# A change to a kernel

A Trainium2 kernel in Tile. Each change is traced through the code before it is run; then its result is given, and at the end why.

## The reference

~~~python
import numpy as np
import jax
import jax.numpy as jnp
def _softmax(x, axis=-1):
    return jax.nn.softmax(x, axis=axis)
def _gelu(x):
    return jax.nn.gelu(x, approximate=True)
def _silu(x):
    return jax.nn.silu(x)
def _sigmoid(x):
    return jax.nn.sigmoid(x)
def _layernorm(x, axis=-1, eps=1e-05):
    m = jnp.mean(x, axis=axis, keepdims=True)
    v = jnp.var(x, axis=axis, keepdims=True)
    return (x - m) / jnp.sqrt(v + eps)
def _scatter_add(tgt, idx, src, axis=0):
    return tgt.at[idx].add(src)
def _segment_sum(src, seg, n):
    return jax.ops.segment_sum(src, seg, n)
kernel_name = 'mk_seq_preln_d1_jaxref_r2_0b256b'
def setup_inputs(seed: int=0):
    np.random.seed(seed)
    _w = jnp.asarray
    def _L0_attn_setup():
        import jax, jax.numpy as jnp
        import numpy as np
        D_MODEL = 512
        D_STATE = 16
        DT_RANK = 64
        DT_MIN, DT_MAX = (0.001, 0.1)
        def _s6(x, A_log, D, x_proj_w, dt_proj_w, dt_proj_b):
            A = -jnp.exp(A_log)
            xp = jnp.einsum('bld,ed->ble', x, x_proj_w)
            d_rank = xp[..., :DT_RANK]
            Bm = xp[..., DT_RANK:DT_RANK + D_STATE]
            Cm = xp[..., DT_RANK + D_STATE:]
            delta = jax.nn.softplus(jnp.einsum('blr,dr->bld', d_rank, dt_proj_w) + dt_proj_b)
            deltaA = jnp.exp(jnp.einsum('bld,dn->bldn', delta, A))
            deltaB_u = jnp.einsum('bld,bln,bld->bldn', delta, Bm, x)
            def step(h, inp):
                dA_t, dBu_t, C_t = inp
                h = dA_t * h + dBu_t
                y = jnp.einsum('bdn,bn->bd', h, C_t)
                return (h, y)
            b, l, d = x.shape
            h0 = jnp.zeros((b, d, D_STATE), x.dtype)
            _, ys = jax.lax.scan(step, h0, (deltaA.transpose(1, 0, 2, 3), deltaB_u.transpose(1, 0, 2, 3), Cm.transpose(1, 0, 2)))
            y = ys.transpose(1, 0, 2) + x * D
            return y
        key = jax.random.key(seed)
        ks = jax.random.split(key, 6)
        x = jax.random.normal(ks[0], (2, 1024, D_MODEL), jnp.float32)
        A_log = jax.random.normal(ks[1], (D_MODEL, D_STATE), jnp.float32)
        D = jax.random.normal(ks[2], (D_MODEL,), jnp.float32)
        x_proj_w = jax.random.normal(ks[3], (DT_RANK + 2 * D_STATE, D_MODEL), jnp.float32) * D_MODEL ** (-0.5)
        dt_init_std = DT_RANK ** (-0.5)
        dt_proj_w = jax.random.uniform(ks[4], (D_MODEL, DT_RANK), jnp.float32, -dt_init_std, dt_init_std)
        dt = jnp.exp(jax.random.uniform(ks[5], (D_MODEL,), jnp.float32) * (np.log(DT_MAX) - np.log(DT_MIN)) + np.log(DT_MIN))
        dt_proj_b = dt + jnp.log(-jnp.expm1(-dt))
        return {'x': x, 'A_log': A_log, 'D': D, 'x_proj_w': x_proj_w, 'dt_proj_w': dt_proj_w, 'dt_proj_b': dt_proj_b}
    _L0_attn_in = _L0_attn_setup()
    def _L0_ffn_setup():
        import jax, jax.numpy as jnp
        import numpy as np
        B, S, IN, OUT = (4, 4096, 512, 512)
        EPS = 1e-06
        def _xla_quantized_matmul(x2d, weight_q, weight_scale):
            amax = jnp.max(jnp.abs(x2d), axis=-1, keepdims=True)
            x_scale = jnp.maximum(amax, EPS) / 127.0
            x_q = jnp.clip(jnp.round(x2d / x_scale), -128, 127).astype(jnp.int8)
            acc = jax.lax.dot_general(x_q, weight_q, (((1,), (1,)), ((), ())), preferred_element_type=jnp.int32)
            return acc.astype(jnp.float32) * x_scale * weight_scale[None, :]
        key = jax.random.key(seed)
        k1, k2, k3, k4 = jax.random.split(key, 4)
        x = jax.random.normal(k1, (B, S, IN), dtype=jnp.float32)
        weight_q = jax.random.randint(k2, (OUT, IN), -128, 128, dtype=jnp.int32).astype(jnp.int8)
        weight_scale = jax.random.uniform(k3, (OUT,), dtype=jnp.float32, minval=0.001, maxval=0.01)
        bias = jax.random.normal(k4, (OUT,), dtype=jnp.float32) * 0.01
        return {'x': x, 'weight_q': weight_q, 'weight_scale': weight_scale, 'bias': bias}
    _L0_ffn_in = _L0_ffn_setup()
    _d = {'L0_attn_x': _L0_attn_in['x'], 'L0_attn_A_log': _L0_attn_in['A_log'], 'L0_attn_D': _L0_attn_in['D'], 'L0_attn_x_proj_w': _L0_attn_in['x_proj_w'], 'L0_attn_dt_proj_w': _L0_attn_in['dt_proj_w'], 'L0_attn_dt_proj_b': _L0_attn_in['dt_proj_b'], 'L0_ffn_weight_q': _L0_ffn_in['weight_q'], 'L0_ffn_weight_scale': _L0_ffn_in['weight_scale'], 'L0_ffn_bias': _L0_ffn_in['bias']}
    _x0 = _d['L0_attn_x']
    _d['L0_attn_x'] = jax.random.normal(jax.random.fold_in(jax.random.key(seed), 1), (8, 2048, 512), dtype=_x0.dtype)
    del _x0
    return _d
def reference(L0_attn_x, L0_attn_A_log, L0_attn_D, L0_attn_x_proj_w, L0_attn_dt_proj_w, L0_attn_dt_proj_b, L0_ffn_weight_q, L0_ffn_weight_scale, L0_ffn_bias):
    def _L0_attn_ref(x, A_log, D, x_proj_w, dt_proj_w, dt_proj_b):
        import jax, jax.numpy as jnp
        import numpy as np
        D_MODEL = 512
        D_STATE = 16
        DT_RANK = 64
        DT_MIN, DT_MAX = (0.001, 0.1)
        def _s6(x, A_log, D, x_proj_w, dt_proj_w, dt_proj_b):
            A = -jnp.exp(A_log)
            xp = jnp.einsum('bld,ed->ble', x, x_proj_w)
            d_rank = xp[..., :DT_RANK]
            Bm = xp[..., DT_RANK:DT_RANK + D_STATE]
            Cm = xp[..., DT_RANK + D_STATE:]
            delta = jax.nn.softplus(jnp.einsum('blr,dr->bld', d_rank, dt_proj_w) + dt_proj_b)
            deltaA = jnp.exp(jnp.einsum('bld,dn->bldn', delta, A))
            deltaB_u = jnp.einsum('bld,bln,bld->bldn', delta, Bm, x)
            def step(h, inp):
                dA_t, dBu_t, C_t = inp
                h = dA_t * h + dBu_t
                y = jnp.einsum('bdn,bn->bd', h, C_t)
                return (h, y)
            b, l, d = x.shape
            h0 = jnp.zeros((b, d, D_STATE), x.dtype)
            _, ys = jax.lax.scan(step, h0, (deltaA.transpose(1, 0, 2, 3), deltaB_u.transpose(1, 0, 2, 3), Cm.transpose(1, 0, 2)))
            y = ys.transpose(1, 0, 2) + x * D
            return y
        return _s6(x, A_log, D, x_proj_w, dt_proj_w, dt_proj_b)
    def _L0_ffn_ref(x, weight_q, weight_scale, bias):
        import jax, jax.numpy as jnp
        import numpy as np
        B, S, IN, OUT = (4, 4096, 512, 512)
        EPS = 1e-06
        def _xla_quantized_matmul(x2d, weight_q, weight_scale):
            amax = jnp.max(jnp.abs(x2d), axis=-1, keepdims=True)
            x_scale = jnp.maximum(amax, EPS) / 127.0
            x_q = jnp.clip(jnp.round(x2d / x_scale), -128, 127).astype(jnp.int8)
            acc = jax.lax.dot_general(x_q, weight_q, (((1,), (1,)), ((), ())), preferred_element_type=jnp.int32)
            return acc.astype(jnp.float32) * x_scale * weight_scale[None, :]
        orig_shape = x.shape
        x2d = x.reshape(-1, orig_shape[-1])
        out = _xla_quantized_matmul(x2d, weight_q, weight_scale)
        out = out.reshape(*orig_shape[:-1], out.shape[-1])
        out = out + bias
        return out
    x = L0_attn_x
    x = x + _L0_attn_ref(_layernorm(x, axis=-1), L0_attn_A_log, L0_attn_D, L0_attn_x_proj_w, L0_attn_dt_proj_w, L0_attn_dt_proj_b)
    x = x + _L0_ffn_ref(_layernorm(x, axis=-1), L0_ffn_weight_q, L0_ffn_weight_scale, L0_ffn_bias)
    return x
_drawn_inputs = setup_inputs
def setup_inputs(seed=0):
    import zlib
    import numpy as np
    out = dict(_drawn_inputs(seed))
    spreads = {}
    factors = {'L0_ffn_bias': 62.251}
    for name, (base, spread) in spreads.items():
        noise = np.random.default_rng([zlib.crc32(name.encode()), seed]).standard_normal(out[name].shape)
        drawn = base * np.exp(spread * noise) if base else spread * noise
        out[name] = jnp.asarray(drawn.astype(out[name].dtype))
    for name, factor in factors.items():
        out[name] = (out[name] * factor).astype(out[name].dtype)
    return out
~~~

## The kernel

This version passes the check below.

~~~python
from contextlib import ExitStack
import concourse.bass as bass
import concourse.tile as tile
from concourse import mybir
from concourse.bass import ds, ts
from concourse.masks import make_identity
from concourse._compat import with_exitstack
F32 = mybir.dt.float32
BF16 = mybir.dt.bfloat16
I8 = mybir.dt.int8
I32 = mybir.dt.int32
AF = mybir.ActivationFunctionType
ALU = mybir.AluOpType
AX = mybir.AxisListType
P = 128
T = 512
LN_EPS = 1e-05
Q_EPS = 1e-06
ROUND = 12582912.0
@with_exitstack
def kernel_body(
    ctx: ExitStack,
    tc: tile.TileContext,
    x: bass.AP,
    a_log: bass.AP,
    d_skip: bass.AP,
    xproj_t: bass.AP,
    dtproj_t: bass.AP,
    dt_b: bass.AP,
    wq_t: bass.AP,
    w_scale: bass.AP,
    bias: bass.AP,
    out: bass.AP,
):
    nc = tc.nc
    B, L, DM = x.shape
    N = a_log.shape[1]
    R = dtproj_t.shape[0]
    E = xproj_t.shape[1]
    OUT = w_scale.shape[0]
    ND = DM // P
    NT = T // P
    G = 4
    NG = N // G
    NPAIR = N // 2
    CPB = L // T
    NCHUNK = B * CPB
    assert OUT == T == DM
    xf = x.flatten_outer_dims().rearrange("(k c p) d -> k p c d", p=P, c=NT)
    of = out.flatten_outer_dims()
    const = ctx.enter_context(tc.tile_pool(name="const", bufs=1))
    xpool = ctx.enter_context(tc.tile_pool(name="xp", bufs=3))
    chan = ctx.enter_context(tc.tile_pool(name="chan", bufs=6))
    bcp = ctx.enter_context(tc.tile_pool(name="bc", bufs=NG))
    work = ctx.enter_context(tc.tile_pool(name="work", bufs=2))
    small = ctx.enter_context(tc.tile_pool(name="small", bufs=4))
    dram = ctx.enter_context(tc.tile_pool(name="dram", bufs=2, space=bass.MemoryType.DRAM))
    ps_y = ctx.enter_context(tc.tile_pool(name="ps_y", bufs=2, space=bass.MemoryType.PSUM))
    ps_a = ctx.enter_context(tc.tile_pool(name="ps_a", bufs=2, space=bass.MemoryType.PSUM))
    ps_h = ctx.enter_context(tc.tile_pool(name="ps_h", bufs=1, space=bass.MemoryType.PSUM))
    ps_m = ctx.enter_context(tc.tile_pool(name="ps_m", bufs=2, space=bass.MemoryType.PSUM))
    nc.scalar.preload_act_table_set("natural_log_exp_and_others")
    x_tiles = {}
    def load_x(k):
        xt = xpool.tile([P, NT, DM], F32, tag="x", name=f"x_{k}")
        nc.sync.dma_start(out=xt, in_=xf[k])
        x_tiles[k] = xt
    load_x(0)
    xproj_sb = const.tile([P, ND, E], F32, name="xproj_sb")
    nc.scalar.dma_start(out=xproj_sb, in_=xproj_t.rearrange("(c p) e -> p c e", p=P))
    dtproj_sb = const.tile([R, DM], F32, name="dtproj_sb")
    nc.scalar.dma_start(out=dtproj_sb, in_=dtproj_t)
    dtb_sb = const.tile([P, ND], F32, name="dtb_sb")
    nc.scalar.dma_start(out=dtb_sb, in_=dt_b.rearrange("(c p) -> p c", p=P))
    dsk_sb = const.tile([P, ND], F32, name="dsk_sb")
    nc.scalar.dma_start(out=dsk_sb, in_=d_skip.rearrange("(c p) -> p c", p=P))
    alog_sb = const.tile([P, ND, N], F32, name="alog_sb")
    nc.scalar.dma_start(out=alog_sb, in_=a_log.rearrange("(c p) n -> p c n", p=P))
    wq_i32 = const.tile([P, ND, OUT // 4], I32, name="wq_i32")
    nc.scalar.dma_start(out=wq_i32, in_=wq_t.rearrange("(c p) o -> p c o", p=P))
    ws_b = const.tile([P, OUT], F32, name="ws_b")
    nc.scalar.dma_start(out=ws_b, in_=w_scale.partition_broadcast(P))
    bias_b = const.tile([P, OUT], F32, name="bias_b")
    nc.scalar.dma_start(out=bias_b, in_=bias.partition_broadcast(P))
    ident = const.tile([P, P], F32, name="ident")
    make_identity(nc, ident)
    ident_h = const.tile([P, P], BF16, name="ident_h")
    nc.vector.tensor_copy(ident_h, ident)
    nhalf = const.tile([P, NT], F32, name="nhalf")
    nc.gpsimd.memset(nhalf, -0.5)
    a_exp = const.tile([P, ND, N], F32, name="a_exp")
    nc.scalar.activation(a_exp, alog_sb, AF.Exp)
    a_neg = const.tile([P, ND, N], F32, name="a_neg")
    nc.vector.tensor_scalar(a_neg, a_exp, -1.0, None, ALU.mult)
    diag_d = const.tile([P, ND, P], F32, name="diag_d")
    for d in range(ND):
        nc.vector.tensor_scalar(diag_d[:, d, :], ident, dsk_sb[:, d : d + 1], None, ALU.mult)
    wq_sb = const.tile([P, ND, OUT], BF16, name="wq_sb")
    nc.vector.tensor_copy(wq_sb, wq_i32.bitcast(I8))
    state = const.tile([P, ND, N], F32, name="state")
    def layernorm_stats(src, n, name):
        mv = small.tile([P, n, 2], F32, tag=f"mv{n}", name=f"mv_{name}")
        for i in range(n):
            st = small.tile([P, 6], F32, tag="st", name=f"st_{name}_{i}")
            nc.vector.bn_stats(st, src(i))
            nc.vector.bn_aggr(mv[:, i, :], st)
        ve = small.tile([P, n], F32, tag=f"ve{n}", name=f"ve_{name}")
        nc.gpsimd.tensor_scalar(ve, mv[:, :, 1], LN_EPS, None, ALU.add)
        rstd = small.tile([P, n], F32, tag=f"rstd{n}", name=f"rstd_{name}")
        nc.gpsimd.tensor_tensor(rstd, ve, nhalf[:, :n], ALU.pow)
        return mv, rstd
    xn_t, delta, du = {}, {}, {}
    bts, cts = {}, {}
    def prep(k):
        xt = x_tiles[k]
        mv, rstd = layernorm_stats(lambda i: xt[:, i, :], NT, f"a{k}")
        yield
        xn = []
        for i in range(NT):
            t = work.tile([P, DM], F32, tag="xn", bufs=NT, name=f"xn_{k}_{i}")
            nc.vector.tensor_scalar(
                t, xt[:, i, :], mv[:, i, 0:1], rstd[:, i : i + 1], ALU.subtract, ALU.mult
            )
            xn.append(t)
            if i % 2:
                yield
        for d in range(ND):
            pt = ps_m.tile([P, T], F32, tag="ps", name=f"pxn_{k}_{d}")
            for i in range(NT):
                nc.tensor.transpose(pt[:, ts(i, P)], xn[i][:, ts(d, P)], ident)
            t = chan.tile([P, T], F32, tag="xnT", bufs=5, name=f"xnT_{k}_{d}")
            nc.scalar.copy(t, pt)
            xn_t[k, d] = t
            yield
        pp = ps_m.tile([P, T], F32, tag="ps", name=f"pxp_{k}")
        for d in range(ND):
            nc.tensor.matmul(
                pp[:E], lhsT=xproj_sb[:, d, :], rhs=xn_t[k, d], start=(d == 0), stop=(d == ND - 1)
            )
        xp = work.tile([P, T], F32, tag="xproj", name=f"xp_{k}")
        nc.scalar.copy(xp[:E], pp[:E])
        bc = dram.tile([2 * N, T], F32, tag="bc", name=f"bc_{k}")
        nc.sync.dma_start(out=bc, in_=xp[R:E])
        for g in range(NG):
            for at, to, tag in ((0, bts, "b"), (N, cts, "c")):
                t = bcp.tile([P, G, T], F32, tag=tag, name=f"{tag}_{k}_{g}")
                nc.sync.dma_start(out=t, in_=bc[ds(at + g * G, G), :].partition_broadcast(P))
                to[k, g] = t
        yield
        for d in range(ND):
            pd = ps_m.tile([P, T], F32, tag="ps", name=f"pdt_{k}_{d}")
            nc.tensor.matmul(
                pd, lhsT=dtproj_sb[:, ts(d, P)], rhs=xp[:R], start=True, stop=True
            )
            b = dtb_sb[:, d : d + 1]
            e = work.tile([P, T], F32, tag="sp_e", name=f"e_{k}_{d}")
            nc.scalar.activation(e, pd, AF.Abs, bias=b)
            r = work.tile([P, T], F32, tag="sp_r", name=f"r_{k}_{d}")
            nc.scalar.activation(r, pd, AF.Relu, bias=b)
            nc.scalar.activation(e, e, AF.Exp, scale=-1.0)
            w = work.tile([P, T], F32, tag="sp_w", name=f"w_{k}_{d}")
            nc.scalar.activation(w, e, AF.Copy, bias=1.0)
            c = work.tile([P, T], F32, tag="sp_c", bufs=1, name=f"c_{k}_{d}")
            nc.scalar.activation(c, w, AF.Copy, bias=-1.0)
            nc.gpsimd.tensor_tensor(c, e, c, ALU.subtract)
            nc.scalar.activation(w, w, AF.Ln)
            nc.gpsimd.tensor_tensor(w, w, c, ALU.add)
            dl = chan.tile([P, T], F32, tag="delta", name=f"delta_{k}_{d}")
            nc.gpsimd.tensor_tensor(dl, w, r, ALU.add)
            u = chan.tile([P, T], F32, tag="du", name=f"du_{k}_{d}")
            nc.gpsimd.tensor_tensor(u, dl, xn_t[k, d], ALU.mult)
            delta[k, d], du[k, d] = dl, u
            yield
    y_sb = {}
    def post(k):
        xt = x_tiles.pop(k)
        for i in range(NT):
            py = ps_m.tile([P, T], F32, tag="ps", name=f"py_{k}_{i}")
            for d in range(ND):
                nc.tensor.transpose(py[:, ts(d, P)], y_sb[k, d][:, ts(i, P)], ident)
            nc.vector.tensor_tensor(xt[:, i, :], py, xt[:, i, :], ALU.add)
            yield
        for i in range(NT):
            x1 = xt[:, i, :]
            mv, rstd = layernorm_stats(lambda _: x1, 1, f"f{k}_{i}")
            z = work.tile([P, DM], F32, tag="z", name=f"z_{k}_{i}")
            nc.vector.tensor_scalar(z, x1, mv[:, 0, 0:1], rstd, ALU.subtract, ALU.mult)
            nc.gpsimd.tensor_tensor(x1, x1, bias_b, ALU.add)
            yield
            am = small.tile([P, 1], F32, tag="am", name=f"am_{k}_{i}")
            nc.vector.tensor_reduce(am, z, AX.X, ALU.max, apply_absolute_value=True)
            xs = small.tile([P, 1], F32, tag="xs", name=f"xs_{k}_{i}")
            nc.vector.tensor_scalar(xs, am, Q_EPS, 1.0 / 127.0, ALU.max, ALU.mult)
            rs = small.tile([P, 1], F32, tag="rs", name=f"rs_{k}_{i}")
            nc.vector.reciprocal(rs, xs)
            nc.vector.tensor_scalar(z, z, rs, ROUND, ALU.mult, ALU.add)
            nc.vector.tensor_scalar(z, z, ROUND - 128.0, ROUND + 127.0, ALU.max, ALU.min)
            q = work.tile([P, DM], BF16, tag="q", name=f"q_{k}_{i}")
            nc.scalar.activation(q, z, AF.Copy, bias=-ROUND)
            yield
            pq = ps_m.tile([P, ND, P], BF16, tag="ps", name=f"pq_{k}_{i}")
            for d in range(ND):
                nc.tensor.transpose(pq[:, d, :], q[:, ts(d, P)], ident_h)
            qt = work.tile([P, ND, P], BF16, tag="qT", name=f"qT_{k}_{i}")
            nc.scalar.copy(qt, pq)
            po = ps_m.tile([P, OUT], F32, tag="ps", name=f"po_{k}_{i}")
            for d in range(ND):
                nc.tensor.matmul(
                    po, lhsT=qt[:, d, :], rhs=wq_sb[:, d, :], start=(d == 0), stop=(d == ND - 1)
                )
            o = work.tile([P, OUT], F32, tag="o", name=f"o_{k}_{i}")
            nc.vector.scalar_tensor_tensor(o, po, xs, ws_b, ALU.mult, ALU.mult)
            nc.gpsimd.tensor_tensor(o, o, x1, ALU.add)
            nc.sync.dma_start(out=of[ds(k * T + i * P, P), :], in_=o)
            yield
    def scan_unit(k, d, p, py):
        first, last = k % CPB == 0, k % CPB == CPB - 1
        g, j = divmod(2 * p, G)
        dl = delta[k, d]
        da = []
        for i in range(2):
            t = ps_a.tile([P, T], F32, tag="da", name=f"da_{k}_{d}_{p}_{i}")
            n = 2 * p + i
            nc.scalar.activation(t, dl, AF.Exp, scale=a_neg[:, d, n : n + 1])
            da.append(t)
        db = work.tile([P, 2, T], F32, tag="db", name=f"db_{k}_{d}_{p}")
        nc.gpsimd.tensor_tensor(
            db, bts[k, g][:, j : j + 2, :], du[k, d].unsqueeze(1).to_broadcast([P, 2, T]), ALU.mult
        )
        h = ps_h.tile([P, 2, T], F32, tag="h", name=f"h_{k}_{d}_{p}")
        for i in range(2):
            n = 2 * p + i
            nc.vector.tensor_tensor_scan(
                h[:, i, :],
                da[i],
                db[:, i, :],
                0.0 if first else state[:, d, n : n + 1],
                ALU.mult,
                ALU.add,
            )
        if not last:
            nc.vector.tensor_copy(state[:, d, 2 * p : 2 * p + 2], h[:, :, T - 1])
        hc = work.tile([P, 2, T], F32, tag="hc", name=f"hc_{k}_{d}_{p}")
        nc.vector.tensor_tensor(hc, h, cts[k, g][:, j : j + 2, :], ALU.mult)
        for i in range(2):
            nc.tensor.matmul(
                py, lhsT=ident, rhs=hc[:, i, :], start=False, stop=(2 * p + i == N - 1)
            )
    for _ in prep(0):
        pass
    if NCHUNK > 1:
        load_x(1)
    before = iter(())
    for k in range(NCHUNK):
        ahead = prep(k + 1) if k + 1 < NCHUNK else iter(())
        unit = 0
        for d in range(ND):
            py = ps_y.tile([P, T], F32, tag="y", name=f"psy_{k}_{d}")
            nc.tensor.matmul(py, lhsT=diag_d[:, d, :], rhs=xn_t.pop((k, d)), start=True, stop=False)
            for p in range(NPAIR):
                scan_unit(k, d, p, py)
                if next(before, 0) == 0 or unit % 2:
                    next(ahead, 0)
                unit += 1
            t = work.tile([P, T], F32, tag="y", bufs=ND + 1, name=f"y_{k}_{d}")
            nc.scalar.copy(t, py)
            y_sb[k, d] = t
            if d == ND // 2 - 1:
                for _ in before:
                    pass
                if k + 2 < NCHUNK:
                    load_x(k + 2)
        for _ in ahead:
            pass
        before = post(k)
    for _ in before:
        pass
_OUT = "out_0_dram"
def kernel(
    L0_attn_x,
    L0_attn_A_log,
    L0_attn_D,
    L0_attn_x_proj_w,
    L0_attn_dt_proj_w,
    L0_attn_dt_proj_b,
    L0_ffn_weight_q,
    L0_ffn_weight_scale,
    L0_ffn_bias,
):
    import numpy as _np
    import concourse.bacc as _bacc
    from concourse.bass_utils import run_bass_kernel_spmd as _run
    given = {
        "x": _np.asarray(L0_attn_x),
        "a_log": _np.asarray(L0_attn_A_log),
        "d_skip": _np.asarray(L0_attn_D),
        "xproj_t": _np.asarray(L0_attn_x_proj_w).T,
        "dtproj_t": _np.asarray(L0_attn_dt_proj_w).T,
        "dt_b": _np.asarray(L0_attn_dt_proj_b),
        "wq_t": _np.ascontiguousarray(_np.asarray(L0_ffn_weight_q).T).view(_np.int32),
        "w_scale": _np.asarray(L0_ffn_weight_scale),
        "bias": _np.asarray(L0_ffn_bias),
    }
    nc = _bacc.Bacc("TRN2", target_bir_lowering=False, num_devices=1)
    arrays, args = {}, []
    for name, a in given.items():
        a = _np.ascontiguousarray(a)
        arrays[f"in_{name}_dram"] = a
        args.append(
            nc.dram_tensor(
                f"in_{name}_dram", a.shape, mybir.dt.from_np(a.dtype), kind="ExternalInput"
            ).ap()
        )
    shape = given["x"].shape
    args.append(nc.dram_tensor(_OUT, shape, F32, kind="ExternalOutput").ap())
    with tile.TileContext(nc) as tc:
        kernel_body(tc, *args)
    r = _run(nc, [arrays], core_ids=[0])
    return r.results[0][_OUT]
~~~

## The check

Each version is built for the chip and then run in the instruction-level simulator with its race detector on. The run must end, and the outputs must be finite and agree with the reference within bounds. A version can fail by a data race, a semaphore race, a deadlock, NaN or inf, wrong values, a read of memory that it has not written, or a refusal by the build. The simulator fills memory that was never written with NaN and refuses most reads of bytes that still belong to an earlier tile. Tile gives a tile its slot at its first write; tiles of one tag take their slots in the order in which the code first writes them, while other ready work may be reordered; a deadlock over slots is found when the kernel is built.

## Change 1, to the kernel above

~~~diff
--- before.py
+++ after.py
@@ -49,21 +49,20 @@
     xf = x.flatten_outer_dims().rearrange("(k c p) d -> k p c d", p=P, c=NT)
     of = out.flatten_outer_dims()
     const = ctx.enter_context(tc.tile_pool(name="const", bufs=1))
-    xpool = ctx.enter_context(tc.tile_pool(name="xp", bufs=3))
-    chan = ctx.enter_context(tc.tile_pool(name="chan", bufs=6))
-    bcp = ctx.enter_context(tc.tile_pool(name="bc", bufs=NG))
+    xpool = ctx.enter_context(tc.tile_pool(name="xp", bufs=4))
+    chan = ctx.enter_context(tc.tile_pool(name="chan", bufs=2))
+    bcp = ctx.enter_context(tc.tile_pool(name="bc", bufs=4))
     work = ctx.enter_context(tc.tile_pool(name="work", bufs=2))
-    small = ctx.enter_context(tc.tile_pool(name="small", bufs=4))
+    small = ctx.enter_context(tc.tile_pool(name="small", bufs=6))
     dram = ctx.enter_context(tc.tile_pool(name="dram", bufs=2, space=bass.MemoryType.DRAM))
-    ps_y = ctx.enter_context(tc.tile_pool(name="ps_y", bufs=2, space=bass.MemoryType.PSUM))
-    ps_a = ctx.enter_context(tc.tile_pool(name="ps_a", bufs=2, space=bass.MemoryType.PSUM))
-    ps_h = ctx.enter_context(tc.tile_pool(name="ps_h", bufs=1, space=bass.MemoryType.PSUM))
+    ps_y = ctx.enter_context(tc.tile_pool(name="ps_y", bufs=1, space=bass.MemoryType.PSUM))
+    ps_b = ctx.enter_context(tc.tile_pool(name="ps_b", bufs=2, space=bass.MemoryType.PSUM))
     ps_m = ctx.enter_context(tc.tile_pool(name="ps_m", bufs=2, space=bass.MemoryType.PSUM))
-    nc.scalar.preload_act_table_set("natural_log_exp_and_others")
+    pin = tc.keep_in_program_order
     x_tiles = {}
     def load_x(k):
         xt = xpool.tile([P, NT, DM], F32, tag="x", name=f"x_{k}")
-        nc.sync.dma_start(out=xt, in_=xf[k])
+        pin(nc.sync.dma_start(out=xt, in_=xf[k]))
         x_tiles[k] = xt
     load_x(0)
     xproj_sb = const.tile([P, ND, E], F32, name="xproj_sb")
@@ -84,8 +83,6 @@
     nc.scalar.dma_start(out=bias_b, in_=bias.partition_broadcast(P))
     ident = const.tile([P, P], F32, name="ident")
     make_identity(nc, ident)
-    ident_h = const.tile([P, P], BF16, name="ident_h")
-    nc.vector.tensor_copy(ident_h, ident)
     nhalf = const.tile([P, NT], F32, name="nhalf")
     nc.gpsimd.memset(nhalf, -0.5)
     a_exp = const.tile([P, ND, N], F32, name="a_exp")
@@ -97,184 +94,339 @@
         nc.vector.tensor_scalar(diag_d[:, d, :], ident, dsk_sb[:, d : d + 1], None, ALU.mult)
     wq_sb = const.tile([P, ND, OUT], BF16, name="wq_sb")
     nc.vector.tensor_copy(wq_sb, wq_i32.bitcast(I8))
-    state = const.tile([P, ND, N], F32, name="state")
-    def layernorm_stats(src, n, name):
-        mv = small.tile([P, n, 2], F32, tag=f"mv{n}", name=f"mv_{name}")
-        for i in range(n):
-            st = small.tile([P, 6], F32, tag="st", name=f"st_{name}_{i}")
-            nc.vector.bn_stats(st, src(i))
-            nc.vector.bn_aggr(mv[:, i, :], st)
-        ve = small.tile([P, n], F32, tag=f"ve{n}", name=f"ve_{name}")
-        nc.gpsimd.tensor_scalar(ve, mv[:, :, 1], LN_EPS, None, ALU.add)
-        rstd = small.tile([P, n], F32, tag=f"rstd{n}", name=f"rstd_{name}")
-        nc.gpsimd.tensor_tensor(rstd, ve, nhalf[:, :n], ALU.pow)
-        return mv, rstd
-    xn_t, delta, du = {}, {}, {}
-    bts, cts = {}, {}
+    state = [const.tile([P, ND], F32, name=f"state_{n}") for n in range(N)]
+    SLOTS = N * ND
+    xn, xn_t, delta, b_t = {}, {}, {}, {}
+    cts, bcs = {}, {}
+    mvs, nmrs, rstds, zs, xss, rss, qts = {}, {}, {}, {}, {}, {}, {}
+    das, pbs, bts, hs, hcs, ys = {}, {}, {}, {}, {}, {}
+    def stats(key, i, n, src):
+        if i == 0:
+            mvs[key] = small.tile([P, n, 2], F32, tag=f"mv{n}", name=f"mv_{key}")
+        st = small.tile([P, 6], F32, tag="st", name=f"st_{key}_{i}")
+        pin(nc.vector.bn_stats(st, src))
+        pin(nc.vector.bn_aggr(mvs[key][:, i, :], st))
+    def rstd_of(key, n):
+        ve = small.tile([P, n], F32, tag=f"ve{n}", name=f"ve_{key}")
+        pin(nc.gpsimd.tensor_scalar(ve, mvs[key][:, :, 1], LN_EPS, None, ALU.add))
+        rstd = small.tile([P, n], F32, tag=f"rstd{n}", name=f"rstd_{key}")
+        pin(nc.gpsimd.tensor_tensor(rstd, ve, nhalf[:, :n], ALU.pow))
+        rstds[key] = rstd
+    def nmr_of(key, n):
+        nmr = small.tile([P, n], F32, tag=f"nmr{n}", name=f"nmr_{key}")
+        pin(
+            nc.vector.scalar_tensor_tensor(
+                nmr, mvs.pop(key)[:, :, 0], -1.0, rstds[key], ALU.mult, ALU.mult
+            )
+        )
+        nmrs[key] = nmr
+    def misc(name):
+        return ps_m.tile([P, T], F32, tag="ps", name=name)
     def prep(k):
+        key = f"a{k}"
+        st = {}
+        def norm(i):
+            if i == 0:
+                xn[k] = chan.tile([P, NT, DM], F32, tag="xn", name=f"xn_{k}")
+            pin(
+                nc.scalar.activation(
+                    xn[k][:, i, :],
+                    x_tiles[k][:, i, :],
+                    AF.Identity,
+                    bias=nmrs[key][:, i : i + 1],
+                    scale=rstds[key][:, i : i + 1],
+                )
+            )
+        def xnt_pe(d):
+            pt = misc(f"pxn_{k}_{d}")
+            for i in range(NT):
+                pin(nc.tensor.transpose(pt[:, ts(i, P)], xn[k][:, i, ts(d, P)], ident))
+            st["pt", d] = pt
+        def xnt_act(d):
+            t = chan.tile([P, T], F32, tag="xnT", bufs=5, name=f"xnT_{k}_{d}")
+            pin(nc.scalar.copy(t, st.pop(("pt", d))))
+            xn_t[k, d] = t
+        def xp_pe(d):
+            if d == 0:
+                st["pp"] = misc(f"pxp_{k}")
+            pin(
+                nc.tensor.matmul(
+                    st["pp"][:E],
+                    lhsT=xproj_sb[:, d, :],
+                    rhs=xn_t[k, d],
+                    start=(d == 0),
+                    stop=(d == ND - 1),
+                )
+            )
+        def xp_act():
+            xp = work.tile([P, T], F32, tag="xproj", bufs=1, name=f"xp_{k}")
+            pin(nc.scalar.copy(xp[:E], st.pop("pp")[:E]))
+            st["xp"] = xp
+            bc = dram.tile([N, T], F32, tag="bc", name=f"bc_{k}")
+            pin(nc.sync.dma_start(out=bc, in_=xp[R + N : E]))
+            bcs[k] = bc
+        def bt_pe():
+            pt = misc(f"pbt_{k}")
+            for i in range(NT):
+                pin(
+                    nc.tensor.transpose(
+                        pt[:, ds(i * E, E)], st["xp"][:E, ts(i, P)], ident[:E, :E]
+                    )
+                )
+            st["pbt"] = pt
+        def bt_act():
+            t = chan.tile([P, NT, N], F32, tag="BT", name=f"BT_{k}")
+            pin(
+                nc.scalar.copy(
+                    t, st.pop("pbt")[:, : NT * E].rearrange("p (i e) -> p i e", e=E)[:, :, R : R + N]
+                )
+            )
+            b_t[k] = t
+        def dt_pe(d):
+            pd = misc(f"pdt_{k}_{d}")
+            pin(
+                nc.tensor.matmul(
+                    pd, lhsT=dtproj_sb[:, ts(d, P)], rhs=st["xp"][:R], start=True, stop=True
+                )
+            )
+            st["pd", d] = pd
+        def softplus(d):
+            if d == 0:
+                delta[k] = chan.tile([P, ND, T], F32, tag="delta", name=f"delta_{k}")
+            pin(
+                nc.scalar.activation(
+                    delta[k][:, d, :], st.pop(("pd", d)), AF.Softplus, bias=dtb_sb[:, d : d + 1]
+                )
+            )
+        def softpluses():
+            softplus(0)
+            dt_pe(2)
+            softplus(1)
+            dt_pe(3)
+            softplus(2)
+            softplus(3)
+        def dlt_pe(i):
+            pt = misc(f"pdl_{k}_{i}")
+            for d in range(ND):
+                pin(nc.tensor.transpose(pt[:, ts(d, P)], delta[k][:, d, ts(i, P)], ident))
+            st["pdl", i] = pt
+        def du(i):
+            t = xn[k][:, i, :]
+            pin(nc.vector.tensor_tensor(t, st.pop(("pdl", i)), t, ALU.mult))
+        steps = []
+        for i in range(NT):
+            steps.append((i, lambda i=i: stats(key, i, NT, x_tiles[k][:, i, :])))
+        steps.append((3, lambda: rstd_of(key, NT)))
+        steps.append((9, lambda: nmr_of(key, NT)))
+        for i in range(NT):
+            steps.append((10 + i, lambda i=i: norm(i)))
+            steps.append((14 + 2 * i, lambda i=i: xnt_pe(i)))
+            steps.append((15 + 2 * i, lambda i=i: xnt_act(i)))
+            steps.append((22 + i, lambda i=i: xp_pe(i)))
+        steps.append((26, xp_act))
+        steps.append((28, bt_pe))
+        steps.append((29, bt_act))
+        steps.append((30, lambda: dt_pe(0)))
+        steps.append((31, lambda: dt_pe(1)))
+        steps.append((32, softpluses))
+        for i in range(NT):
+            steps.append((35 + 2 * i, lambda i=i: dlt_pe(i)))
+            steps.append((36 + 2 * i, lambda i=i: du(i)))
+        return steps
+    def post(k):
         xt = x_tiles[k]
-        mv, rstd = layernorm_stats(lambda i: xt[:, i, :], NT, f"a{k}")
-        yield
-        xn = []
-        for i in range(NT):
-            t = work.tile([P, DM], F32, tag="xn", bufs=NT, name=f"xn_{k}_{i}")
-            nc.vector.tensor_scalar(
-                t, xt[:, i, :], mv[:, i, 0:1], rstd[:, i : i + 1], ALU.subtract, ALU.mult
-            )
-            xn.append(t)
-            if i % 2:
-                yield
-        for d in range(ND):
-            pt = ps_m.tile([P, T], F32, tag="ps", name=f"pxn_{k}_{d}")
-            for i in range(NT):
-                nc.tensor.transpose(pt[:, ts(i, P)], xn[i][:, ts(d, P)], ident)
-            t = chan.tile([P, T], F32, tag="xnT", bufs=5, name=f"xnT_{k}_{d}")
-            nc.scalar.copy(t, pt)
-            xn_t[k, d] = t
-            yield
-        pp = ps_m.tile([P, T], F32, tag="ps", name=f"pxp_{k}")
-        for d in range(ND):
-            nc.tensor.matmul(
-                pp[:E], lhsT=xproj_sb[:, d, :], rhs=xn_t[k, d], start=(d == 0), stop=(d == ND - 1)
-            )
-        xp = work.tile([P, T], F32, tag="xproj", name=f"xp_{k}")
-        nc.scalar.copy(xp[:E], pp[:E])
-        bc = dram.tile([2 * N, T], F32, tag="bc", name=f"bc_{k}")
-        nc.sync.dma_start(out=bc, in_=xp[R:E])
-        for g in range(NG):
-            for at, to, tag in ((0, bts, "b"), (N, cts, "c")):
-                t = bcp.tile([P, G, T], F32, tag=tag, name=f"{tag}_{k}_{g}")
-                nc.sync.dma_start(out=t, in_=bc[ds(at + g * G, G), :].partition_broadcast(P))
-                to[k, g] = t
-        yield
-        for d in range(ND):
-            pd = ps_m.tile([P, T], F32, tag="ps", name=f"pdt_{k}_{d}")
-            nc.tensor.matmul(
-                pd, lhsT=dtproj_sb[:, ts(d, P)], rhs=xp[:R], start=True, stop=True
-            )
-            b = dtb_sb[:, d : d + 1]
-            e = work.tile([P, T], F32, tag="sp_e", name=f"e_{k}_{d}")
-            nc.scalar.activation(e, pd, AF.Abs, bias=b)
-            r = work.tile([P, T], F32, tag="sp_r", name=f"r_{k}_{d}")
-            nc.scalar.activation(r, pd, AF.Relu, bias=b)
-            nc.scalar.activation(e, e, AF.Exp, scale=-1.0)
-            w = work.tile([P, T], F32, tag="sp_w", name=f"w_{k}_{d}")
-            nc.scalar.activation(w, e, AF.Copy, bias=1.0)
-            c = work.tile([P, T], F32, tag="sp_c", bufs=1, name=f"c_{k}_{d}")
-            nc.scalar.activation(c, w, AF.Copy, bias=-1.0)
-            nc.gpsimd.tensor_tensor(c, e, c, ALU.subtract)
-            nc.scalar.activation(w, w, AF.Ln)
-            nc.gpsimd.tensor_tensor(w, w, c, ALU.add)
-            dl = chan.tile([P, T], F32, tag="delta", name=f"delta_{k}_{d}")
-            nc.gpsimd.tensor_tensor(dl, w, r, ALU.add)
-            u = chan.tile([P, T], F32, tag="du", name=f"du_{k}_{d}")
-            nc.gpsimd.tensor_tensor(u, dl, xn_t[k, d], ALU.mult)
-            delta[k, d], du[k, d] = dl, u
-            yield
-    y_sb = {}
-    def post(k):
-        xt = x_tiles.pop(k)
-        for i in range(NT):
-            py = ps_m.tile([P, T], F32, tag="ps", name=f"py_{k}_{i}")
+        st = {}
+        def residual(i):
+            pin(nc.vector.tensor_tensor(xt[:, i, :], ys.pop((k, i)), xt[:, i, :], ALU.add))
+        def norm(i):
+            key = f"f{k}_{i}"
+            nmr_of(key, 1)
+            z = work.tile([P, DM], F32, tag="z", bufs=4, name=f"z_{k}_{i}")
+            pin(nc.scalar.activation(z, xt[:, i, :], AF.Identity, bias=nmrs.pop(key), scale=rstds.pop(key)))
+            zs[i] = z
+            pin(nc.gpsimd.tensor_tensor(xt[:, i, :], xt[:, i, :], bias_b, ALU.add))
+        def amax(i):
+            am = small.tile([P, 1], F32, tag="am", name=f"am_{k}_{i}")
+            pin(nc.vector.tensor_reduce(am, zs[i], AX.X, ALU.max, apply_absolute_value=True))
+            xs = small.tile([P, 1], F32, tag="xs", name=f"xs_{k}_{i}")
+            pin(nc.vector.tensor_scalar(xs, am, Q_EPS, 1.0 / 127.0, ALU.max, ALU.mult))
+            rs = small.tile([P, 1], F32, tag="rs", name=f"rs_{k}_{i}")
+            pin(nc.vector.reciprocal(rs, xs))
+            xss[i], rss[i] = xs, rs
+        def rnd(i):
+            pin(nc.scalar.activation(zs[i], zs[i], AF.Copy, bias=ROUND, scale=rss.pop(i)))
+        def q_pe(i):
+            pz = misc(f"pz_{k}_{i}")
+            z = zs.pop(i)
             for d in range(ND):
-                nc.tensor.transpose(py[:, ts(d, P)], y_sb[k, d][:, ts(i, P)], ident)
-            nc.vector.tensor_tensor(xt[:, i, :], py, xt[:, i, :], ALU.add)
-            yield
-        for i in range(NT):
-            x1 = xt[:, i, :]
-            mv, rstd = layernorm_stats(lambda _: x1, 1, f"f{k}_{i}")
-            z = work.tile([P, DM], F32, tag="z", name=f"z_{k}_{i}")
-            nc.vector.tensor_scalar(z, x1, mv[:, 0, 0:1], rstd, ALU.subtract, ALU.mult)
-            nc.gpsimd.tensor_tensor(x1, x1, bias_b, ALU.add)
-            yield
-            am = small.tile([P, 1], F32, tag="am", name=f"am_{k}_{i}")
-            nc.vector.tensor_reduce(am, z, AX.X, ALU.max, apply_absolute_value=True)
-            xs = small.tile([P, 1], F32, tag="xs", name=f"xs_{k}_{i}")
-            nc.vector.tensor_scalar(xs, am, Q_EPS, 1.0 / 127.0, ALU.max, ALU.mult)
-            rs = small.tile([P, 1], F32, tag="rs", name=f"rs_{k}_{i}")
-            nc.vector.reciprocal(rs, xs)
-            nc.vector.tensor_scalar(z, z, rs, ROUND, ALU.mult, ALU.add)
-            nc.vector.tensor_scalar(z, z, ROUND - 128.0, ROUND + 127.0, ALU.max, ALU.min)
-            q = work.tile([P, DM], BF16, tag="q", name=f"q_{k}_{i}")
-            nc.scalar.activation(q, z, AF.Copy, bias=-ROUND)
-            yield
-            pq = ps_m.tile([P, ND, P], BF16, tag="ps", name=f"pq_{k}_{i}")
+                pin(nc.tensor.transpose(pz[:, ts(d, P)], z[:, ts(d, P)], ident))
+            st["pz", i] = pz
+        def q_act(i):
+            qt = work.tile([P, ND, P], BF16, tag="qT", name=f"qT_{k}_{i}")
+            pin(
+                nc.scalar.activation(
+                    qt, st.pop(("pz", i)).rearrange("p (d t) -> p d t", t=P), AF.Copy, bias=-ROUND
+                )
+            )
+            qts[i] = qt
+        def o_pe(i):
+            po = misc(f"po_{k}_{i}")
+            qt = qts.pop(i)
             for d in range(ND):
-                nc.tensor.transpose(pq[:, d, :], q[:, ts(d, P)], ident_h)
-            qt = work.tile([P, ND, P], BF16, tag="qT", name=f"qT_{k}_{i}")
-            nc.scalar.copy(qt, pq)
-            po = ps_m.tile([P, OUT], F32, tag="ps", name=f"po_{k}_{i}")
-            for d in range(ND):
-                nc.tensor.matmul(
-                    po, lhsT=qt[:, d, :], rhs=wq_sb[:, d, :], start=(d == 0), stop=(d == ND - 1)
-                )
+                pin(
+                    nc.tensor.matmul(
+                        po, lhsT=qt[:, d, :], rhs=wq_sb[:, d, :], start=(d == 0), stop=(d == ND - 1)
+                    )
+                )
+            st["po", i] = po
+        def o_out(i):
             o = work.tile([P, OUT], F32, tag="o", name=f"o_{k}_{i}")
-            nc.vector.scalar_tensor_tensor(o, po, xs, ws_b, ALU.mult, ALU.mult)
-            nc.gpsimd.tensor_tensor(o, o, x1, ALU.add)
-            nc.sync.dma_start(out=of[ds(k * T + i * P, P), :], in_=o)
-            yield
-    def scan_unit(k, d, p, py):
-        first, last = k % CPB == 0, k % CPB == CPB - 1
-        g, j = divmod(2 * p, G)
-        dl = delta[k, d]
-        da = []
-        for i in range(2):
-            t = ps_a.tile([P, T], F32, tag="da", name=f"da_{k}_{d}_{p}_{i}")
-            n = 2 * p + i
-            nc.scalar.activation(t, dl, AF.Exp, scale=a_neg[:, d, n : n + 1])
-            da.append(t)
-        db = work.tile([P, 2, T], F32, tag="db", name=f"db_{k}_{d}_{p}")
-        nc.gpsimd.tensor_tensor(
-            db, bts[k, g][:, j : j + 2, :], du[k, d].unsqueeze(1).to_broadcast([P, 2, T]), ALU.mult
+            pin(nc.vector.scalar_tensor_tensor(o, st.pop(("po", i)), xss.pop(i), ws_b, ALU.mult, ALU.mult))
+            pin(nc.gpsimd.tensor_tensor(o, o, xt[:, i, :], ALU.add))
+            pin(nc.sync.dma_start(out=of[ds(k * T + i * P, P), :], in_=o))
+        steps = []
+        for i in range(NT):
+            steps.append((5 + i, lambda i=i: residual(i)))
+            steps.append((10 + 2 * i, lambda i=i: stats(f"f{k}_{i}", 0, 1, xt[:, i, :])))
+            steps.append((10 + 2 * i, lambda i=i: rstd_of(f"f{k}_{i}", 1)))
+            steps.append((17 + 2 * i, lambda i=i: norm(i)))
+            steps.append((20 + 2 * i, lambda i=i: amax(i)))
+            steps.append((23 + 2 * i, lambda i=i: rnd(i)))
+            steps.append(((43, 45, 49, 53)[i], lambda i=i: q_pe(i)))
+            steps.append(((44, 46, 50, 54)[i], lambda i=i: q_act(i)))
+            steps.append(((47, 51, 55, 57)[i], lambda i=i: o_pe(i)))
+            steps.append(((48, 52, 56, 58)[i], lambda i=i: o_out(i)))
+        return steps
+    LAST = NCHUNK * N
+    def exp_unit(u):
+        s, d = divmod(u, ND)
+        if s >= LAST:
+            return
+        k, n = divmod(s, N)
+        t = work.tile([P, T], F32, tag="da", bufs=6, name=f"da_{k}_{n}_{d}")
+        pin(nc.scalar.activation(t, delta[k][:, d, :], AF.Exp, scale=a_neg[:, d, n : n + 1]))
+        das[u] = t
+    def bt_piece(s, i):
+        if s >= LAST:
+            return
+        k, n = divmod(s, N)
+        if i == 0:
+            bts[s] = work.tile([P, NT, DM], F32, tag="bT", bufs=3, name=f"bT_{k}_{n}")
+        pin(
+            nc.scalar.activation(
+                bts[s][:, i, :], xn[k][:, i, :], AF.Copy, scale=b_t[k][:, i, n : n + 1]
+            )
         )
-        h = ps_h.tile([P, 2, T], F32, tag="h", name=f"h_{k}_{d}_{p}")
-        for i in range(2):
-            n = 2 * p + i
+    def b_pe(u):
+        s, d = divmod(u, ND)
+        if s >= LAST:
+            return
+        k, n = divmod(s, N)
+        pb = ps_b.tile([P, T], F32, tag="b", name=f"pb_{k}_{n}_{d}")
+        for i in range(NT):
+            pin(nc.tensor.transpose(pb[:, ts(i, P)], bts[s][:, i, ts(d, P)], ident))
+        pbs[u] = pb
+    def scan(u):
+        s, d = divmod(u, ND)
+        k, n = divmod(s, N)
+        if d == 0:
+            hs[s] = work.tile([P, ND, T], F32, tag="h", bufs=3, name=f"h_{k}_{n}")
+        pin(
             nc.vector.tensor_tensor_scan(
-                h[:, i, :],
-                da[i],
-                db[:, i, :],
-                0.0 if first else state[:, d, n : n + 1],
+                hs[s][:, d, :],
+                das.pop(u),
+                pbs.pop(u),
+                0.0 if k % CPB == 0 else state[n][:, d : d + 1],
                 ALU.mult,
                 ALU.add,
             )
-        if not last:
-            nc.vector.tensor_copy(state[:, d, 2 * p : 2 * p + 2], h[:, :, T - 1])
-        hc = work.tile([P, 2, T], F32, tag="hc", name=f"hc_{k}_{d}_{p}")
-        nc.vector.tensor_tensor(hc, h, cts[k, g][:, j : j + 2, :], ALU.mult)
-        for i in range(2):
-            nc.tensor.matmul(
-                py, lhsT=ident, rhs=hc[:, i, :], start=False, stop=(2 * p + i == N - 1)
-            )
-    for _ in prep(0):
-        pass
+        )
+    def load_c(s):
+        if s >= LAST:
+            return
+        k, n = divmod(s, N)
+        t = bcp.tile([P, 2, T], F32, tag="c", name=f"c_{k}_{n}")
+        pin(nc.sync.dma_start(out=t, in_=bcs[k][ds(n, 2), :].partition_broadcast(P)))
+        cts[s // 2] = t
+    def c_mult(s):
+        if s < 0 or s >= LAST:
+            return
+        k, n = divmod(s, N)
+        h = hs.pop(s)
+        if k % CPB != CPB - 1:
+            pin(nc.gpsimd.tensor_copy(state[n], h[:, :, T - 1]))
+        hc = work.tile([P, ND, T], F32, tag="hc", bufs=2, name=f"hc_{k}_{n}")
+        c = cts[s // 2][:, n % 2, :]
+        pin(nc.gpsimd.tensor_tensor(hc, h, c.unsqueeze(1).to_broadcast([P, ND, T]), ALU.mult))
+        hcs[s] = hc
+    def y_pe(s, i):
+        if s < 0 or s >= LAST:
+            return
+        k, n = divmod(s, N)
+        if n == 0:
+            y = ps_y.tile([P, DM], F32, tag=f"y{i}", name=f"y_{k}_{i}")
+            ys[k, i] = y
+            for d in range(ND):
+                pin(
+                    nc.tensor.matmul(
+                        y[:, ts(d, P)],
+                        lhsT=xn_t[k, d][:, ts(i, P)],
+                        rhs=diag_d[:, d, :],
+                        start=(d == 0),
+                        stop=False,
+                        skip_group_check=True,
+                    )
+                )
+        y = ys[k, i]
+        for d in range(ND):
+            pin(
+                nc.tensor.matmul(
+                    y[:, ts(d, P)],
+                    lhsT=hcs[s][:, d, ts(i, P)],
+                    rhs=ident,
+                    is_transpose=True,
+                    start=False,
+                    stop=(n == N - 1 and d == ND - 1),
+                    skip_group_check=True,
+                )
+            )
+    for _, step in prep(0):
+        step()
     if NCHUNK > 1:
         load_x(1)
-    before = iter(())
-    for k in range(NCHUNK):
-        ahead = prep(k + 1) if k + 1 < NCHUNK else iter(())
-        unit = 0
-        for d in range(ND):
-            py = ps_y.tile([P, T], F32, tag="y", name=f"psy_{k}_{d}")
-            nc.tensor.matmul(py, lhsT=diag_d[:, d, :], rhs=xn_t.pop((k, d)), start=True, stop=False)
-            for p in range(NPAIR):
-                scan_unit(k, d, p, py)
-                if next(before, 0) == 0 or unit % 2:
-                    next(ahead, 0)
-                unit += 1
-            t = work.tile([P, T], F32, tag="y", bufs=ND + 1, name=f"y_{k}_{d}")
-            nc.scalar.copy(t, py)
-            y_sb[k, d] = t
-            if d == ND // 2 - 1:
-                for _ in before:
-                    pass
-                if k + 2 < NCHUNK:
-                    load_x(k + 2)
-        for _ in ahead:
-            pass
-        before = post(k)
-    for _ in before:
-        pass
+    load_c(0)
+    load_c(2)
+    for s in range(2):
+        for i in range(NT):
+            bt_piece(s, i)
+    for u in range(4):
+        exp_unit(u)
+    b_pe(0)
+    for k in range(NCHUNK + 1):
+        todo = [[] for _ in range(SLOTS)]
+        if k > 0:
+            for slot, step in post(k - 1):
+                todo[slot].append(step)
+        if k + 1 < NCHUNK:
+            for slot, step in prep(k + 1):
+                todo[slot].append(step)
+        for slot in range(SLOTS):
+            u = k * SLOTS + slot
+            s, d = divmod(u, ND)
+            if d == 0:
+                c_mult(s - 1)
+                if s % 2 == 0:
+                    load_c(s + 4)
+            if k < NCHUNK:
+                exp_unit(u + 4)
+                bt_piece(s + 2, d)
+                b_pe(u + 1)
+                scan(u)
+            y_pe(s - 2, d)
+            for step in todo[slot]:
+                step()
+        if k + 2 < NCHUNK:
+            load_x(k + 2)
 _OUT = "out_0_dram"
 def kernel(
     L0_attn_x,
~~~

### Trace

1. Hunks in order.
   - Pools: `xp` 4, `chan` 2, `bc` 4, `small` 6; PSUM becomes `ps_y` bufs=1 (tags y0..y3), `ps_b` 2, `ps_m` 2; the preload is removed; `pin = tc.keep_in_program_order` is added.
   - `ident_h` is removed; `state` becomes 16 tiles `[P, ND]`.
   - The helpers become `stats`, `rstd_of`, `nmr_of`, `misc`, with dicts carrying tiles between steps.
   - `prep` returns a list of `(slot, step)`; it adds B transposed (`BT`), Softplus, and `du` in place over `xn`.
   - `post` returns a list too; the clamp is dropped and fp32 transposes replace the BF16 ones.
   - The scan is split into `exp_unit`, `bt_piece`, `b_pe`, `scan`, `load_c`, `c_mult`, `y_pe`; y accumulates by `is_transpose=True`.
   - The driver runs `prep(0)` directly, then 64 slots per chunk through `todo`.

2. PSUM banks. Tags y0..y3 take 4 banks, `ps_b` 2 and `ps_m` 2, so 8 of 8, each tile 2 KiB or less. This fits.

3. SBUF bytes per partition.
   - x: 4 × 8192 = 32768.
   - chan: xn 16384, xnT 10240, BT 512, delta 16384 = 43520.
   - c: 16384.
   - work: 2048 + 8192 + 2048 + 4096 + 12288 + 24576 + 24576 + 16384 = 94208.
   - const is about 17760 and small about 2304.
   - The total is about 206944, against about 208 KiB. Space remains.

4. Steady state, scan side. In slot u the order is `exp_unit(u + 4)`, `bt_piece(s + 2, d)`, `b_pe(u + 1)`, `scan(u)`, `y_pe(s - 2, d)`.
   - da: units u..u+4 are live, 5 of 6.
   - pb: u and u+1 are live, 2 of 2, and `scan(u-1)` has released the reused one.
   - bT: `bT_{s+2}` replaces `bT_{s-1}`, whose last `b_pe` was issued in slot d=2 of s-1.
   - hc: `hc_{s-1}` replaces `hc_{s-3}`, read by `y_pe` during s-1.
   - c: `load_c(s + 4)` replaces the pair s-4, s-3, already multiplied.
   No cycle appears.

5. Is y finished before the residual reads it? For n=15 of chunk k, `y_pe(s - 2, i)` runs at slots 4..7 of iteration k+1, and `residual(i)` at 5+i, that is 5..8. The next `y_{k+1}_i` is allocated at slots 8..11. The slot numbers close this.

6. Does an accumulating fp32 transpose add? In the group, `start=(d == 0)` clears the bank's bits once; the columns of d=1..3 then find clear bits and overwrite. The later transposes use `start=False`. The Trainium skill's PSUM page says 1- and 2-byte transposes never add, and that an fp32 transpose set its bits, unlike a narrower one. The operands here are F32, so addition is the consistent reading, though the page does not state it outright for trn2.

7. Is dropping the clamp harmful? `xs = max(am, Q_EPS)/127`, so |z·rs| is about 127 within rounding and rounds to at most 127. `AF.Copy` with `bias=ROUND` and a `[P,1]` scale is one fused multiply-add according to the skill's ScalarE page. The values hold.

8. `AF.Softplus` is a new function name. No printed line says which table set holds it, and the Trainium skill does not say either; nothing rests on it here.

9. Steady state of `prep(k+1)`, sorted by slot through `todo`.
   - `norm` runs at 10, 11, 12, 13; `xnt_pe` at 14, 16, 18, 20; `xnt_act` at 15, 17, 19, 21; `xp_pe` at 22..25; `xp_act` at 26.
   - All four `norm` calls precede the first `xnt_pe`, as needed, because `xnt_pe(d)` reads every row block: `for i in range(NT): ... transpose(pt[:, ts(i, P)], xn[k][:, i, ts(d, P)], ident)`.
   - du ends at slot 42, before `bt_piece` first reads the new chunk at slot 56. Delta is complete at 32, before slot 60.
   These are sound.

10. Prologue: `for _, step in prep(0): step()`. The slot number is discarded and the list is not sorted, so execution follows append order. Does append order keep the same dependencies? The list begins with four `stats`, `rstd_of`, `nmr_of`. Then this loop appends per i:
   `steps.append((10 + i, lambda i=i: norm(i)))`, `steps.append((14 + 2 * i, lambda i=i: xnt_pe(i)))`, `steps.append((15 + 2 * i, ... xnt_act(i)))`, `steps.append((22 + i, ... xp_pe(i)))`.
   So the order is norm(0), xnt_pe(0), xnt_act(0), xp_pe(0), norm(1), xnt_pe(1), and so on.

11. First trip by hand. `norm(0)` allocates `xn_0` as `[P, 4, 512]` and writes only `xn[0][:, 0, :]`, 2 KiB of 8 KiB. `xnt_pe(0)` then transposes `xn[0][:, 0, 0:128]`, `[:, 1, 0:128]`, `[:, 2, 0:128]` and `[:, 3, 0:128]`. The last three lie in bytes 2048..8191, which are first written by `norm(1)`, `norm(2)` and `norm(3)`, later in program order.
   Could Tile repair the order? Dependencies follow trace order, so `norm(1)` after `xnt_pe(0)` is a write-after-read, and the later write waits. Both are pinned as well. The read therefore truly comes first.

12. Could those bytes hold something valid? `xn_0` is the first tile of tag `xn`, in its own pool slots, and no earlier instruction writes that tag. The bytes are never written, so they hold the NaN fill. `xnt_pe(1)` repeats the fault with row blocks 2 and 3, `xnt_pe(2)` with block 3; only `xnt_pe(3)` is whole.

13. Consequence if the read were let through: `xnT_0_0` columns 128..511 become NaN, `xp_pe(0)` spreads them through `pp`, then delta, B and C. The steps behind this loop (`xp_act`, `bt_pe`, `dt_pe`, `softpluses`, `dlt_pe`, `du`) are appended in a workable order and add no separate fault.

14. PSUM in this order: `pp` is allocated after pt 0 and held while pt 1..3 come and go one at a time, so two `ps_m` slots are enough. No deadlock precedes the read.

15. Weighing. Steps 2 to 7, 9 and 14 close; step 8 stays open without evidence. Steps 10 to 12 give a fault certain on every schedule: the prologue runs a slot-tagged list in append order, and the first transpose on chunk 0 reads three quarters of its input before anything writes it. NaN follows as the symptom, but the unwritten read is met first. The forecast is a failure by reading never-written memory.

Verdict before the run: it reads memory that it has not written, or goes out of bounds (chance of passing: 4 in 100).

### Result

The version produced NaN or inf.

~~~text
NonfiniteError: pxn_0_0_157 has 49152 nan elements, 75%
~~~

## Trying a fix

Steps 10 to 12 found this fault. The message's `pxn_0_0` is the output of `xnt_pe(0)`; its 49152 NaN elements are 128 × 384, row blocks 1 to 3, or 75% of 128 × 512. The prologue needs slot order, with append order kept inside a slot.

~~~diff
--- before.py
+++ after.py
@@ -391,5 +391,5 @@
                 )
             )
-    for _, step in prep(0):
+    for _, step in sorted(prep(0), key=lambda e: e[0]):
         step()
     if NCHUNK > 1:
~~~

Slots 10 to 13 now write all of `xn_0` before slot 14 transposes it. The sort is stable, so `stats(3)` stays before `rstd_of`, and every reader keeps its producer ahead. At most two `ps_m` tiles are live, and no space is added. The order matches the steady state, which steps 5 and 9 closed. What the first fault may have hidden is the fp32 accumulating transpose and `AF.Softplus`, both still unrun. Chance of passing: 85 in 100.

The patched version passed the check.

The pass confirms that slot order in the prologue closes the fault and that the fp32 accumulating transposes and `AF.Softplus` meet the check; it was not run on a chip. The patch cures the order, gives up no part of the change, and the main loop already went by slot.

## Why change 1 failed

Dependencies follow trace order: a write traced after a read waits behind it, so it cannot supply that read. The rule is read from the code's order and how Tile orders accesses. Before the change, `prep` was a generator whose first loop wrote all of `xn` before its transpose loop, so draining it was safe. A chip would be harmed too: by the code it would transpose whatever those bytes held, not normalised x. Not run.

The trace in hindsight. The forecast was right about the cause, and steps 10 to 12 decided it. One step was false in part: step 15 says "NaN follows as the symptom, but the unwritten read is met first"; the read was not refused, and the first report was NaN in the transpose output. The kind of failure forecast there and in the verdict, a read of never-written memory, was therefore not the kind reported. Step 6 inferred fp32 accumulation from what the PSUM page says of narrower transposes and of the bits, and step 8 left `AF.Softplus` open; the patched version passes with both, which settles them for the check, not for a chip. The trace named no second fault, and the run showed none.

To carry over. When straight-line code becomes a list of steps tagged with slots, check every consumer of that list, the prologue included, for whether it runs by slot or by append order, and list what each step reads before the later appended steps write it.
